# A change to a kernel

A Trainium2 kernel in raw Bass. Each change is traced through the code before it is run; then its result is given, and at the end why.

## The inputs

The reference program's inputs, by name, type and shape:

~~~text
L0_attn_x: float32 [8, 256, 128]
L0_attn_W_in: float32 [256, 128]
L0_attn_W_conv: float32 [128, 1, 4]
L0_attn_b_conv: float32 [128]
L0_attn_W_xproj: float32 [32, 128]
L0_attn_W_dt: float32 [128, 128]
L0_attn_b_dt: float32 [128]
L0_attn_A_log: float32 [128, 16]
L0_attn_ln_gamma: float32 [128]
L0_attn_ln_beta: float32 [128]
L0_attn_W_out: float32 [128, 128]
L0_attn_b_out: float32 [128]
L0_ffn_gate_w: float32 [8, 128]
L0_ffn_gate_up_w: float32 [8, 1024, 128]
L0_ffn_down_w: float32 [8, 128, 512]
~~~

## The kernel

This version passes the check below. Parts that the changes do not touch are left out, as marked.

~~~python
from contextlib import ExitStack
import concourse.bass as bass
from concourse import mybir
ALU = mybir.AluOpType
ACT = mybir.ActivationFunctionType
AX = mybir.AxisListType
F32 = mybir.dt.float32
F32R = mybir.dt.float32r
BF16 = mybir.dt.bfloat16
I32 = mybir.dt.int32
U32 = mybir.dt.uint32
P = 128
B, L, D = 8, 256, 128
T = B * L
C = T // P
GROUPS, GC = 4, C // 4
GT = GC * P
E, F, TOPK = 8, 512, 2
# ... lines 19 to 26 left out
N = 16
TAPS = 4
PAD = TAPS
BLEN = L + PAD
# ... lines 31 to 36 stand in the diff
K_JP1 = K_TILE + C
K_P = K_JP1 + J
K_SEL = K_P + 1
K_COLS = K_SEL + 2 * N
V_BCONV, V_BDT, V_GAMMA, V_BETA, V_CONV = 0, 1, 2, 3, 4
V_ALOG = V_CONV + TAPS
V_COLS = V_ALOG + N
M_INX, M_INZ, M_DT, M_OUT, M_BOUT, M_BC = 0, D, 2 * D, 3 * D, 4 * D, 5 * D
M_GATE = M_BC + BCR
M_COLS = M_GATE + E
assert HEAD + LOOPS * RING == NT - 1
def past(value):
    return not isinstance(value, int) or value > 0
# ... lines 50 to 56 left out
def macaron_block(nc, x_in, experts_in, consts_in, vectors_in, mats_in, out):
    with ExitStack() as ctx:
        def sb(name, shape, dt=F32):
            return ctx.enter_context(nc.sbuf_tensor(name, shape, dt))
        def sem(name):
            return ctx.enter_context(nc.semaphore(name))
        xn_dram = [nc.dram_tensor(f"xn_rows_{l}", (T, D), F32).ap() for l in range(2)]
        y_dram = [nc.dram_tensor(f"expert_rows_{l}", (TOPK * T, D), F32).ap() for l in range(2)]
        ps = ctx.enter_context(nc.psum_tensor("ps", [P, 8, 512], F32))
        consts = sb("consts", [P, K_COLS])
        vectors = sb("vectors", [P, V_COLS])
        mats = sb("mats", [P, M_COLS])
        ident = consts[:, K_IDENT:K_IDENT + P]
# ... lines 70 to 77 left out
        neg_half = sb("neg_half", [P, C])
        conv_rows = sb("conv_rows", [P, TAPS, P])
        conv_w = sb("conv_w", [P, TAPS, P])
        out_g = sb("out_g", [P, P])
        out_w = sb("out_w", [P, P])
        out_c = sb("out_c", [P, P])
        beta_b = sb("beta_b", [P, P])
        neg_a = sb("neg_a", [P, N])
        x = sb("x", [P, C, D])
        xn = sb("xn", [P, C, D])
        xnT = sb("xnT", [P, B, BLEN])
        stats = sb("stats", [P, C, 6])
# ... lines 90 to 95 stand in the diff
        rank = sb("rank", [P, C, E])
        top = sb("top", [P, TOPK, C, E])
# ... lines 98 to 103 left out
        half_w = sb("half_w", [P, TOPK, C])
# ... lines 105 to 132 left out
        gelu = sb("gelu", [P, F])
        hact = sb("hact", [P, F])
# ... lines 135 to 138 left out
        ybuf = staging[:].rearrange("p a b -> p (a b)")[:, 0:3 * 2 * GC * D].rearrange(
            "p (r k c d) -> p r k c d", r=3, k=TOPK, c=GC)
        gate = sb("gate", [P, T])
        delta = xn[:].rearrange("p c d -> p (c d)")
        hc = shared[:, 0:4 * GT].rearrange("p (r t) -> p r t", r=4)
        silu = shared[:, 4 * GT:6 * GT].rearrange("p (r t) -> p r t", r=2)
# ... lines 145 to 151 stand in the diff
        x_loaded = [sem(f"x_loaded_{g}") for g in range(GROUPS)]
        w_loaded = [sem(f"w_loaded_{i}") for i in range(2)]
        w_hi_done, w_lo_done = sem("w_hi_done"), sem("w_lo_done")
        dve_order, act_order, pool_order = sem("dve_order"), sem("act_order"), sem("pool_order")
# ... lines 156 to 162 stand in the diff
        picked_ready, prefix_ready = sem("picked_ready"), sem("prefix_ready")
        onehot_ready, onehot_used = sem("onehot_ready"), sem("onehot_used")
        ids_ready, index_ready = sem("ids_ready"), sem("index_ready")
        gathered = [sem(f"gathered_{r}") for r in range(RING)]
        scattered = [sem(f"scattered_{r}") for r in range(RING)]
        x_turned, xT_hi_done, xT_ready = sem("x_turned"), sem("xT_hi_done"), sem("xT_ready")
        gate_done, gelu_done = sem("gate_done"), sem("gelu_done")
        up_done, hact_done = sem("up_done"), sem("hact_done")
# ... lines 171 to 183 stand in the diff
        yvar_ready, yrstd_ready = sem("yvar_ready"), sem("yrstd_ready")
        stored = sem("stored")
        def spread(ap, axis, shape):
            return ap.unsqueeze(axis).to_broadcast(shape)
        def batch_pair(q):
            return xnT[:, 2 * q:2 * q + 2, PAD:BLEN]
        def grp(g):
            return slice(g * GC, (g + 1) * GC)
        block = ctx.enter_context(nc.Block())
        @block.sync
        def _(sp):
# ... lines 195 to 205 left out
            for l in range(2):
                rows = xn_dram[l].rearrange("(c p) d -> p c d", p=P)
# ... lines 208 to 218 left out
            for g in range(GROUPS):
                sp.wait_ge(x_moved, GROUPS + g + 1)
                sp.dma_start(out[:, grp(g), :], x[:, grp(g), :]).then_inc(stored, 16)
            sp.wait_ge(stored, 16 * GROUPS)
        @block.gpsimd
        def _(pool):
            order = [0]
            def chain(ins):
                order[0] += 1
                ins.then_inc(pool_order, 1)
                pool.wait_ge(pool_order, order[0])
            pool.memset(ones_b[:], 1.0)
            pool.memset(ones_f[:], 1.0)
# ... lines 232 to 241 stand in the diff
                pool.tensor_tensor(w_down[:, e, :, 1, :], staging[:, e % 2, GU:WCOLS].rearrange("p (f d) -> p f d", f=FC),
                                   w_down[:, e, :, 0, :].bitcast(F32), ALU.subtract).then_inc(w_lo_done, 1)
            def ffn(l):
# ... lines 245 to 260 left out
                for g in range(GROUPS):
                    pool.wait_ge(xn_stored[g], 16 * (l + 1))
# ... lines 263 to 268 left out
                        put(t - 2 * RING)
                for t in range(NT - RING, NT):
# ... lines 271 to 290 stand in the diff
                    if not ring_new:
                        pool.wait_ge(hc_summed, k - 3)
                    pool.tensor_tensor(hc[:, n % 4, :], hs[:, n % 4, :], c_row[:, n % 4, :],
                                       ALU.mult).then_inc(hc_ready, 1)
                for n in range(N):
                    step(n, n, n < 4)
                with pool.Fori(1, GROUPS) as q:
# ... lines 298 to 324 stand in the diff
                nc.scalar.copy(w_down[:, e, :, 0, :], staging[:, e % 2, GU:WCOLS].rearrange("p (f d) -> p f d", f=FC)
                               ).then_inc(w_hi_done, 1)
            def ffn(l):
                t0 = l * NT
                act.wait_ge(ldiff_ready, l + 1)
                nc.scalar.activation(e2[:], ldiff[:], ACT.Exp).then_inc(e2_ready, 1)
                def x_hi(t, r):
                    act.wait_ge(x_turned, t0 + t + 1)
                    if past(t0 + t - RING + 1):
                        act.wait_ge(up_done, t0 + t - RING + 1)
                    nc.scalar.copy(xT_hi[:, r, :], ps[:, 0, 0:P]).then_inc(xT_hi_done, 1)
# ... lines 336 to 342 stand in the diff
                    if past(t0 + t - RING + 1):
                        act.wait_ge(down_done, t0 + t - RING + 1)
                    nc.scalar.copy(hT_hi[:, r, :], ps[:, 3, :]).then_inc(hT_hi_done, 1)
                def y_first(t):
# ... lines 347 to 349 left out
                    nc.scalar.copy(ya[:], ps[:, 4, 0:D]).then_inc(ya_done, 1)
                def step(i, r):
                    h_hi(i - 1, (r - 1) % RING)
                    act_gelu(i)
                    if not (isinstance(i, int) and i == NT - 1):
                        x_hi(i + 1, (r + 1) % RING)
                    if not (isinstance(i, int) and i == 1):
                        y_first(i - 2)
# ... lines 358 to 360 left out
                tile_steps(act, step)
                h_hi(NT - 1, (NT - 1) % RING)
# ... lines 363 to 406 stand in the diff
            act.wait_ge(setup_mm, 2)
            nc.scalar.copy(out_w[:], ps[:, 6, 0:P]).then_inc(setup_copied, 1)
            nc.scalar.activation(neg_a[:], vectors[:, V_ALOG:V_ALOG + N], ACT.Exp).then_inc(act_order, 1)
            order[0] += 1
            act.wait_ge(act_order, order[0])
            nc.scalar.mul(neg_a[:], neg_a[:], -1.0).then_inc(act_order, 1)
# ... lines 413 to 448 stand in the diff
                pe.matmul(ps[:, 3, 0:w], tri_b[:], flat, start=True, stop=False)
# ... lines 450 to 459 left out
            def ffn(l):
                t0 = l * NT
                def turn_x(t, r, n):
# ... lines 463 to 465 left out
                    pe.transpose(ps[:, 0, 0:P], xg[:, r, :], ident).then_inc(x_turned, 1)
                def gate_p(t, r):
                    pe.wait_ge(xT_ready, t0 + t + 1)
                    if past(t0 + t):
                        pe.wait_ge(gelu_done, t0 + t)
                    split_product(ps[:, 1, :], xT_hi[:, r, :], xT_lo[:, r, :],
# ... lines 472 to 485 stand in the diff
                    pe.wait_ge(hT_ready, t0 + t + 1)
                    if past(t0 + t):
# ... lines 488 to 507 left out
                def step(i, r):
                    turn_h(i - 1)
                    gate_p(i, r)
                    up_p(i, r)
                    after, before = (r + 1) % RING, (r + 1) % RING
                    if not (isinstance(i, int) and i == NT - 1):
                        n = (i + 1) // RING if isinstance(i, int) else turns_before(i, r)
                        turn_x(i + 1, after, n)
                    if not (isinstance(i, int) and i == 1):
                        down_p(i - 2, before)
                    if not (isinstance(i, int) and i == NT - 1):
                        read_expert(i + 1, after)
# ... lines 520 to 524 left out
                with pe.Fori(0, LOOPS) as m:
                    loop_m[0] = m
                    for u in range(RING):
                        step(m * RING + (HEAD + u), (HEAD + u) % RING)
                step(NT - 1, (NT - 1) % RING)
                turn_h(NT - 1)
# ... lines 531 to 554 stand in the diff
                        pe.wait_ge(bx_ready, k - 1)
                    pe.matmul(ps[:, n % 2, :], sel_b[0:BCR, n:n + 1].to_broadcast([BCR, P]),
                              bc[0:BCR, bass.ds(q * GT, GT)], start=True, stop=True).then_inc(b_spread, 1)
                    if not first:
                        pe.wait_ge(c_copied, k - 1)
                    pe.matmul(ps[:, 2 + n % 2, :], sel_b[0:BCR, N + n:N + n + 1].to_broadcast([BCR, P]),
                              bc[0:BCR, bass.ds(q * GT, GT)], start=True, stop=True).then_inc(c_spread, 1)
                def sum_states(q, n, first):
                    k = q * N + n
                    pe.wait_ge(hc_ready, k + 1)
# ... lines 565 to 574 left out
                with pe.Fori(1, GROUPS - 1) as q:
                    for n in range(N):
                        sum_states(q, n, False)
                        spread_bc(q + (n + LAG) // N, (n + LAG) % N, False)
                for n in range(N):
# ... lines 580 to 600 stand in the diff
            m.then_inc(setup_mm, 1)
            pe.matmul(ps[:, 6, 0:P], consts[:, K_CENTRE:K_CENTRE + P], out_g[:], start=True, stop=True).then_inc(setup_mm, 1)
# ... lines 603 to 611 stand in the diff
        def _(dve):
            order = [0]
            def chain(ins):
# ... lines 615 to 645 stand in the diff
                        i = dve.tensor_tensor(beats[:, :, e, 0:e], lg[:, :, 0:e],
                                              lg[:, :, e:e + 1].to_broadcast([P, C, e]), ALU.is_ge)
# ... lines 648 to 705 left out
            def ffn(l):
                t0 = l * NT
                def x_lo(t, r):
# ... lines 709 to 711 left out
                    dve.tensor_tensor(xT_lo[:, r, :], ps[:, 0, 0:P], xT_hi[:, r, :].bitcast(F32),
                                      ALU.subtract).then_inc(xT_ready, 1)
                def h_act(t):
                    dve.wait_ge(up_done, t0 + t + 1)
# ... lines 716 to 722 stand in the diff
                        dve.wait_ge(down_done, t0 + t - RING + 1)
                    dve.tensor_tensor(hT_lo[:, r, :], ps[:, 3, :], hT_hi[:, r, :].bitcast(F32),
                                      ALU.subtract).then_inc(hT_ready, 1)
                def y_sum(t, r, n):
# ... lines 727 to 729 left out
                    dve.tensor_tensor(ysb[:, r, :], ps[:, 4, D:2 * D], ya[:], ALU.add).then_inc(y_ready, 1)
                def step(i, r, m=None):
                    h_lo(i - 1, (r - 1) % RING)
                    h_act(i)
                    if not (isinstance(i, int) and i == NT - 1):
                        x_lo(i + 1, (r + 1) % RING)
                    if not (isinstance(i, int) and i == 1):
                        n = (i - 2) // RING if m is None else m + (HEAD + (r - HEAD) % RING - 2) // RING
                        y_sum(i - 2, (r - 2) % RING, n)
# ... lines 739 to 746 left out
                step(NT - 1, (NT - 1) % RING)
                h_lo(NT - 1, (NT - 1) % RING)
# ... lines 749 to 831 stand in the diff
            for k in range(TAPS):
                dve.tensor_scalar(conv_rows[:, k, :], mats[:, M_INX:M_INX + D], vectors[:, V_CONV + k:V_CONV + k + 1],
                                  None, ALU.mult)
            dve.tensor_scalar(out_g[:], mats[:, M_OUT:M_OUT + D], vectors[:, V_GAMMA:V_GAMMA + 1], None, ALU.mult)
            dve.tensor_copy(beta_b[:], vectors[:, V_BETA:V_BETA + 1].to_broadcast([P, P])).then_inc(consts_ready, 1)
            route(0)
# ... lines 838 to 846 stand in the diff
                add_experts(1, g)
_INS = ["x_rows", "experts", "consts", "vectors", "mats"]
# ... lines 849 to 887 left out
~~~

## The check

Each version is built for the chip and then run in the instruction-level simulator with its race detector on. The run must end, and the outputs must be finite and agree with the reference within bounds. A version can fail by a data race, a semaphore race, a deadlock, NaN or inf, wrong values, a read of memory that it has not written, or a refusal by the build. The simulator fills memory that was never written with NaN and refuses most reads of bytes that still belong to an earlier tile.

## Change 1, to the kernel above

~~~diff
--- before.py
+++ after.py
@@ -31,6 +31,9 @@
 EPS = 1e-5
 BC_PARTS = 3
 BCR = BC_PARTS * 2 * N
+IN_BANK, Z_BANK, DT_BANK, BC_BANK, DECAY_BANK = 2, 4, 6, 7, 4
+TURN_BANK = (0, 0, 4)
+LOGITS_BANK = (2, 7)
 LAG = 4
 K_IOTA, K_TRI, K_CENTRE, K_IDENT = 0, P, 2 * P, 3 * P
 K_TILE = 4 * P
@@ -90,6 +93,9 @@
         mv = sb("mv", [P, C, 2])
         var_e = sb("var_e", [P, C])
         rstd = sb("rstd", [P, C])
+        yrstd = sb("yrstd", [P, C])
+        var_y = sb("var_y", [P, C])
+        shift = sb("shift", [P, C])
         lg = sb("lg", [P, C, E])
         shared = sb("shared", [P, max(8 * GT, C * E * E + (T // GROUPS) * TOPK + 3 * J * NT // 2)])
         beats = shared[:, 0:C * E * E].rearrange("p (c e o) -> p c e o", c=C, e=E)
@@ -145,7 +151,7 @@
         soft = shared[:, 0:4 * GT]
         c_row = shared[:, 4 * GT:8 * GT].rearrange("p (r t) -> p r t", r=4)
         bc = sb("bc", [P, T], BF16)
-        bc_rest = sb("bc_rest", [P, GT])
+        bc_rest = sb("bc_rest", [2 * 2 * N, GT])
         rings = staging[:].rearrange("p a b -> p (a b)")[:, 0:6 * GT].rearrange("p (r t) -> p r t", r=6)
         bx, hs = rings[:, 0:2], rings[:, 2:6]
         consts_in_s, vectors_in_s, mats_in_s = sem("consts_loaded"), sem("vectors_loaded"), sem("mats_loaded")
@@ -156,7 +162,8 @@
         consts_ready = sem("consts_ready")
         setup_mm, setup_copied = sem("setup_mm"), sem("setup_copied")
         xnT_padded = sem("xnT_padded")
-        var_ready, rstd_ready, xn_ready = sem("var_ready"), sem("rstd_ready"), sem("xn_ready")
+        var_ready, rstd_ready, shift_ready = sem("var_ready"), sem("rstd_ready"), sem("shift_ready")
+        xn_ready = sem("xn_ready")
         xn_turned, xnT_ready = sem("xn_turned"), sem("xnT_ready")
         xn_stored = [sem(f"xn_stored_{g}") for g in range(GROUPS)]
         logits_ready, ldiff_ready, e2_ready = sem("logits_ready"), sem("ldiff_ready"), sem("e2_ready")
@@ -171,13 +178,15 @@
         h_turned, hT_hi_done, hT_ready = sem("h_turned"), sem("hT_hi_done"), sem("hT_ready")
         down_done, ya_done, y_ready = sem("down_done"), sem("ya_done"), sem("y_ready")
         y_loaded = [sem(f"y_loaded_{i}") for i in range(3)]
+        y_scaled = sem("y_scaled")
         x_moved = sem("x_moved")
         xz_done, silu_done, gate_ready = sem("xz_done"), sem("silu_done"), sem("gate_ready")
         proj_done, abs_done, exp_done, log_done = sem("proj_done"), sem("abs_done"), sem("exp_done"), sem("log_done")
         pos_done = sem("pos_done")
         dg_ready, bc_hi_done, bc_rest_done, bc_mid_done, bc_ready = (
             sem("dg_ready"), sem("bc_hi_done"), sem("bc_rest_done"), sem("bc_mid_done"), sem("bc_ready"))
-        cb_added = sem("cb_added")
+        cb_added, decay_padded, delta_ready = sem("cb_added"), sem("decay_padded"), sem("delta_ready")
+        pool_delta_ready, pool_dg_ready = sem("pool_delta_ready"), sem("pool_dg_ready")
         b_spread, c_spread, c_copied, decay_ready = sem("b_spread"), sem("c_spread"), sem("c_copied"), sem("decay_ready")
         bx_ready, h_ready, hc_ready, hc_summed = sem("bx_ready"), sem("h_ready"), sem("hc_ready"), sem("hc_summed")
         yT_ready, y_turned, out_done, out_added = sem("yT_ready"), sem("y_turned"), sem("out_done"), sem("out_added")
@@ -232,10 +241,14 @@
             pool.memset(picked[:, C, :], 0.0)
             pool.memset(xnT[:, :, 0:PAD], 0.0).then_inc(xnT_padded, 1)
             chain(pool.memset(neg_half[:], -0.5))
-            def rsqrt(g, source, value, done):
-                v = slice(g * GC, (g + 1) * GC)
-                pool.wait_ge(source, value)
-                pool.tensor_tensor(rstd[:, v], var_e[:, v], neg_half[:, v], ALU.pow).then_inc(done, 1)
+            def rsqrt(s, g):
+                v = grp(g)
+                pool.wait_ge(var_ready, s * GROUPS + g + 1)
+                pool.tensor_tensor(rstd[:, v], var_e[:, v], neg_half[:, v], ALU.pow).then_inc(rstd_ready, 1)
+            def rsqrt_y(g):
+                v = grp(g)
+                pool.wait_ge(yvar_ready, g + 1)
+                pool.tensor_tensor(yrstd[:, v], var_y[:, v], neg_half[:, v], ALU.pow).then_inc(yrstd_ready, 1)
             def w_rest(e):
                 pool.wait_ge(w_hi_done, e + 1)
                 pool.tensor_tensor(w_lo[:, e, :], staging[:, e % 2, 0:GU], w_hi[:, e, :].bitcast(F32), ALU.subtract)
@@ -271,20 +284,20 @@
                     put(t)
             def mamba():
                 for g in range(GROUPS):
-                    rsqrt(g, var_ready, GROUPS + g + 1, rstd_ready)
+                    rsqrt(1, g)
                 pool.wait_ge(setup_copied, 3)
                 pool.wait_ge(xn_ready, 2 * GROUPS)
                 pool.tensor_tensor(x[:], x[:], spread(out_c[:], 1, [P, C, D]), ALU.add).then_inc(cb_added, 1)
                 pool.wait_ge(cb_added, 1)
-                for q in range(GROUPS):
+                for q in range(2, GROUPS):
                     cols = slice(q * GT, (q + 1) * GT)
-                    pool.wait_ge(bc_rest_done, q + 1)
-                    chain(pool.tensor_copy(bc[32:64, cols], bc_rest[32:64, :]))
-                    pool.tensor_copy(bc[64:96, cols], bc_rest[64:96, :]).then_inc(bc_mid_done, 1)
-                    pool.wait_ge(bc_mid_done, q + 1)
-                    pool.tensor_tensor(bc[64:96, cols], bc_rest[64:96, :], bc[64:96, cols],
-                                       ALU.subtract).then_inc(bc_ready, 1)
-                    pool.wait_ge(bc_ready, q + 1)
+                    pool.wait_ge(log_done, q + 1)
+                    pool.wait_ge(pos_done, q + 1)
+                    pool.tensor_tensor(delta[:, cols], delta[:, cols], soft[:, cols], ALU.add
+                                       ).then_inc(pool_delta_ready, 1)
+                    pool.wait_ge(pool_delta_ready, q - 1)
+                    pool.tensor_tensor(gate[:, cols], gate[:, cols], delta[:, cols], ALU.mult).then_inc(pool_dg_ready, 1)
+                    pool.wait_ge(pool_dg_ready, q - 1)
                 def step(k, n, ring_new):
                     pool.wait_ge(h_ready, k + 1)
                     pool.wait_ge(c_copied, k + 1)
@@ -298,27 +311,40 @@
                     for n in range(N):
                         step(q * N + n, n, False)
             for g in range(GROUPS):
-                rsqrt(g, var_ready, g + 1, rstd_ready)
+                rsqrt(0, g)
             for e in range(E):
                 w_rest(e)
             ffn(0)
             mamba()
+            rsqrt_y(0)
             for g in range(GROUPS):
-                rsqrt(g, yvar_ready, g + 1, yrstd_ready)
-            for g in range(GROUPS):
-                rsqrt(g, var_ready, 2 * GROUPS + g + 1, rstd_ready)
+                if g + 1 < GROUPS:
+                    rsqrt_y(g + 1)
+                rsqrt(2, g)
             ffn(1)
         @block.scalar
         def _(act):
-            def copy_turned(s):
-                for g in range(GROUPS):
-                    copy_group(s, g)
-            def copy_group(s, g):
+            def copy_turned(s, g):
                 act.wait_ge(xn_turned, s * GROUPS + g + 1)
-                nc.scalar.copy(batch_pair(g), ps[:, LNB[s] + g % 2, :].rearrange("p (b t) -> p b t", b=2)
+                nc.scalar.copy(batch_pair(g), ps[:, TURN_BANK[s] + g % 2, :].rearrange("p (b t) -> p b t", b=2)
                                ).then_inc(xnT_ready, 1)
             order = [0]
-            LNB = (0, 4, 4)
+            def normalise(s, g):
+                act.wait_ge(shift_ready, s * GROUPS + g + 1)
+                if s:
+                    act.wait_ge(xn_stored[g], 16)
+                for c in range(g * GC, (g + 1) * GC):
+                    i = nc.scalar.activation(xn[:, c, :], x[:, c, :], ACT.Identity, bias=shift[:, c:c + 1],
+                                             scale=rstd[:, c:c + 1])
+                i.then_inc(xn_ready, 1)
+            def scale_experts(l, g):
+                loads = sum(1 for i in range(l * GROUPS + g + 1) if i % GROUPS % 3 == g % 3)
+                act.wait_ge(y_loaded[g % 3], 16 * TOPK * loads)
+                for k in range(TOPK):
+                    for c in range(GC):
+                        i = nc.scalar.activation(ybuf[:, g % 3, k, c, :], ybuf[:, g % 3, k, c, :], ACT.Copy,
+                                                 scale=half_w[:, k, g * GC + c:g * GC + c + 1])
+                    i.then_inc(y_scaled, 1)
             def split_weights(e):
                 act.wait_ge(w_loaded[e % 2], 16 * (e // 2 + 1))
                 nc.scalar.copy(w_hi[:, e, :], staging[:, e % 2, 0:GU])
@@ -336,7 +362,7 @@
                 def act_gelu(t):
                     act.wait_ge(gate_done, t0 + t + 1)
                     if past(t0 + t):
-                        act.wait_ge(hact_done, t0 + t)
+                        act.wait_ge(hact_done, 2 * (t0 + t))
                     nc.scalar.activation(gelu[:], ps[:, 1, :], ACT.Gelu).then_inc(gelu_done, 1)
                 def h_hi(t, r):
                     act.wait_ge(h_turned, t0 + t + 1)
@@ -363,44 +389,74 @@
                 y_first(NT - 2)
                 y_first(NT - 1)
             def mamba():
-                for q in range(GROUPS):
+                def input_silu(q):
                     act.wait_ge(xz_done, q + 1)
                     if q >= 2:
                         act.wait_ge(gate_ready, q - 1)
-                    nc.scalar.activation(silu[:, q % 2, :], ps[:, q % 2, :], ACT.Silu,
+                    nc.scalar.activation(silu[:, q % 2, :], ps[:, IN_BANK + q % 2, :], ACT.Silu,
                                          bias=vectors[:, V_BCONV:V_BCONV + 1]).then_inc(silu_done, 1)
-                for q in range(GROUPS):
+                def split_bc(q):
                     cols = slice(q * GT, (q + 1) * GT)
                     act.wait_ge(proj_done, q + 1)
-                    nc.scalar.activation(soft[:, cols], ps[:, 4 + q % 2, :], ACT.Abs,
+                    nc.scalar.copy(bc[0:BCR, cols], ps[0:BCR, BC_BANK, :]).then_inc(bc_hi_done, 1)
+                    nc.scalar.activation(soft[:, cols], ps[:, DT_BANK, :], ACT.Abs,
                                          bias=vectors[:, V_BDT:V_BDT + 1]).then_inc(abs_done, 1)
-                    nc.scalar.copy(bc[0:BCR, cols], ps[0:BCR, 6 + q % 2, :]).then_inc(bc_hi_done, 1)
+                    act.wait_ge(bc_rest_done, q + 1)
+                    nc.scalar.copy(bc[0:2 * 2 * N, cols], bc_rest[:]).then_inc(bc_mid_done, 1)
+                scale_experts(0, 0)
+                scale_experts(0, 1)
+                normalise(1, 0)
+                for j in range(GROUPS + 2):
+                    if j < GROUPS:
+                        copy_turned(1, j)
+                    if j + 2 < GROUPS:
+                        scale_experts(0, j + 2)
+                    if j + 1 < GROUPS:
+                        normalise(1, j + 1)
+                    if 1 <= j < GROUPS + 1:
+                        input_silu(j - 1)
+                    if j >= 2:
+                        split_bc(j - 2)
                 act.wait_ge(abs_done, GROUPS)
                 nc.scalar.activation(soft, soft, ACT.Exp, scale=-1.0).then_inc(exp_done, 1)
                 act.wait_ge(exp_done, 1)
                 for q in range(GROUPS):
                     cols = slice(q * GT, (q + 1) * GT)
                     nc.scalar.activation(soft[:, cols], soft[:, cols], ACT.Ln, bias=1.0).then_inc(log_done, 1)
-                def step(q, n, first):
-                    k = q * N + n
+                def decay(q, n):
+                    from_delta = delta[:, bass.ds(q * GT, GT)].rearrange("p (b t) -> p b t", b=2)[:, :, 1:L]
+                    to = ps[:, DECAY_BANK + n % 2, :].rearrange("p (b t) -> p b t", b=2)[:, :, 1:L]
+                    nc.scalar.activation(to, from_delta, ACT.Exp, scale=neg_a[:, n:n + 1]).then_inc(decay_ready, 1)
+                def copy_c(k, n, first, ring_new):
+                    act.wait_ge(c_spread, k + 1)
+                    if not ring_new:
+                        act.wait_ge(hc_ready, k - 3)
                     if not first:
-                        act.wait_ge(h_ready, k - 1)
-                        if past(k - 3):
-                            act.wait_ge(hc_ready, k - 3)
-                    act.wait_ge(c_spread, k + 1)
+                        act.wait_ge(h_ready, k)
                     nc.scalar.copy(c_row[:, n % 4, :], ps[:, 2 + n % 2, :]).then_inc(c_copied, 1)
-                    nc.scalar.activation(ps[:, 4 + n % 2, :], delta[:, bass.ds(q * GT, GT)], ACT.Exp,
-                                         scale=neg_a[:, n:n + 1]).then_inc(decay_ready, 1)
-                act.wait_ge(dg_ready, GROUPS)
+                act.wait_ge(decay_padded, 1)
+                act.wait_ge(delta_ready, 1)
+                decay(0, 0)
                 for n in range(N):
-                    step(0, n, n < 2)
-                with act.Fori(1, GROUPS) as q:
+                    if n == N - 1:
+                        act.wait_ge(delta_ready, 2)
+                        act.wait_ge(pool_delta_ready, 2)
+                    copy_c(n, n, n < 1, n < 4)
+                    decay((n + 1) // N, (n + 1) % N)
+                with act.Fori(1, GROUPS - 1) as q:
                     for n in range(N):
-                        step(q, n, False)
-            split_weights(0)
-            split_weights(1)
-            copy_turned(0)
-            for e in range(2, E):
+                        copy_c(q * N + n, n, False, False)
+                        decay(q + (n + 1) // N, (n + 1) % N)
+                for n in range(N):
+                    copy_c((GROUPS - 1) * N + n, n, False, False)
+                    if n + 1 < N:
+                        decay(GROUPS - 1, n + 1)
+            for g in range(GROUPS + 1):
+                if g < GROUPS:
+                    normalise(0, g)
+                if g:
+                    copy_turned(0, g - 1)
+            for e in range(E):
                 split_weights(e)
             act.wait_ge(setup_mm, 1)
             nc.scalar.copy(conv_w[:].rearrange("p a b -> p (a b)"), ps[:, 5, :]).then_inc(setup_copied, 1)
@@ -413,36 +469,39 @@
             order[0] += 1
             act.wait_ge(act_order, order[0])
             ffn(0)
-            copy_turned(1)
             mamba()
-            copy_turned(2)
+            for g in range(GROUPS + 1):
+                if g < GROUPS:
+                    normalise(2, g)
+                if g:
+                    copy_turned(2, g - 1)
             ffn(1)
+            for g in range(GROUPS):
+                scale_experts(1, g)
         @block.tensor
         def _(pe):
-            LNB = (0, 4, 4)
-            def turn_group(s):
-                for g in range(GROUPS):
-                    pe.wait_ge(xn_ready, s * GROUPS + g + 1)
-                    if g >= 2:
-                        pe.wait_ge(xnT_ready, s * GROUPS + g - 1)
-                    for c in range(GC):
-                        t = pe.transpose(ps[:, LNB[s] + g % 2, c * P:(c + 1) * P], xn[:, g * GC + c, :], ident)
-                    t.then_inc(xn_turned, 1)
+            def turn_group(s, g):
+                pe.wait_ge(xn_ready, s * GROUPS + g + 1)
+                if g >= 2:
+                    pe.wait_ge(xnT_ready, s * GROUPS + g - 1)
+                for c in range(GC):
+                    t = pe.transpose(ps[:, TURN_BANK[s] + g % 2, c * P:(c + 1) * P], xn[:, g * GC + c, :], ident)
+                t.then_inc(xn_turned, 1)
             gu_hi, gu_lo = (w[:].rearrange("p e w -> p (e w)") for w in (w_hi, w_lo))
             dn_hi_lo = w_down[:].rearrange("p e f s d -> p (e f s d)")
             def split_product(acc, x_hi, x_lo, w_cols):
                 pe.matmul(acc, x_hi, gu_hi[:, w_cols], start=True, stop=False)
                 pe.matmul(acc, x_hi, gu_lo[:, w_cols], start=False, stop=False)
                 return pe.matmul(acc, x_lo, gu_hi[:, w_cols], start=False, stop=True)
+            def logits(l, g):
+                pe.wait_ge(xnT_ready, 2 * l * GROUPS + g + 1)
+                for c in range(GC):
+                    at = 2 * g + c // 2, PAD + (c % 2) * P
+                    m = pe.matmul(ps[:, LOGITS_BANK[l], (g * GC + c) * E:(g * GC + c + 1) * E],
+                                  xnT[:, at[0], at[1]:at[1] + P], mats[:, M_GATE:M_GATE + E],
+                                  start=True, stop=True)
+                m.then_inc(logits_ready, 1)
             def route(l):
-                for g in range(GROUPS):
-                    pe.wait_ge(xnT_ready, 2 * l * GROUPS + g + 1)
-                    for c in range(GC):
-                        at = 2 * g + c // 2, PAD + (c % 2) * P
-                        m = pe.matmul(ps[:, 2, (g * GC + c) * E:(g * GC + c + 1) * E],
-                                      xnT[:, at[0], at[1]:at[1] + P], mats[:, M_GATE:M_GATE + E],
-                                      start=True, stop=True)
-                m.then_inc(logits_ready, 1)
                 pe.wait_ge(picked_ready, l + 1)
                 flat = picked[:].rearrange("p c e -> p (c e)")
                 w = (C + 1) * E
@@ -472,14 +531,15 @@
                                   bass.ds(expert(r) * GU, F)).then_inc(gate_done, 1)
                 def up_p(t, r):
                     if past(t0 + t):
-                        pe.wait_ge(hact_done, t0 + t)
+                        pe.wait_ge(hact_done, 2 * (t0 + t))
                     split_product(ps[:, 2, :], xT_hi[:, r, :], xT_lo[:, r, :],
                                   bass.ds(expert(r) * GU + F, F)).then_inc(up_done, 1)
                 def turn_h(t):
-                    pe.wait_ge(hact_done, t0 + t + 1)
                     if past(t0 + t):
                         pe.wait_ge(hT_ready, t0 + t)
                     for f in range(FC):
+                        if f % 2 == 0:
+                            pe.wait_ge(hact_done, 2 * (t0 + t) + f // 2 + 1)
                         m = pe.transpose(ps[:, 3, f * P:(f + 1) * P], hact[:, f * P:(f + 1) * P], ident)
                     m.then_inc(h_turned, 1)
                 def down_p(t, r):
@@ -531,24 +591,32 @@
                 down_p(NT - 2, (NT - 2) % RING)
                 down_p(NT - 1, (NT - 1) % RING)
             def mamba():
-                for q in range(GROUPS):
+                def through_w_in(q):
                     if q >= 2:
                         pe.wait_ge(gate_ready, q - 1)
                     pe.wait_ge(xnT_ready, GROUPS + q + 1)
                     for k in range(TAPS):
-                        pe.matmul(ps[:, q % 2, :], conv_w[:, k, :], xnT[:, 2 * q:2 * q + 2, PAD - TAPS + 1 + k:PAD - TAPS + 1 + k + L],
+                        start = PAD - TAPS + 1 + k
+                        pe.matmul(ps[:, IN_BANK + q % 2, :], conv_w[:, k, :], xnT[:, 2 * q:2 * q + 2, start:start + L],
                                   start=(k == 0), stop=(k == TAPS - 1))
-                    pe.matmul(ps[:, 2 + q % 2, :], mats[:, M_INZ:M_INZ + D], batch_pair(q),
+                    pe.matmul(ps[:, Z_BANK + q % 2, :], mats[:, M_INZ:M_INZ + D], batch_pair(q),
                               start=True, stop=True).then_inc(xz_done, 1)
-                for q in range(GROUPS):
+                def through_w_dt(q):
                     cols = slice(q * GT, (q + 1) * GT)
                     pe.wait_ge(gate_ready, q + 1)
-                    if q >= 2:
-                        pe.wait_ge(pos_done, q - 1)
-                        pe.wait_ge(bc_rest_done, q - 1)
-                    pe.matmul(ps[:, 4 + q % 2, :], mats[:, M_DT:M_DT + D], gate[:, cols], start=True, stop=True)
-                    pe.matmul(ps[0:BCR, 6 + q % 2, :], mats[:, M_BC:M_BC + BCR], gate[:, cols],
+                    if q:
+                        pe.wait_ge(abs_done, q)
+                        pe.wait_ge(pos_done, q)
+                    pe.matmul(ps[0:BCR, BC_BANK, :], mats[:, M_BC:M_BC + BCR], gate[:, cols], start=True, stop=True)
+                    pe.matmul(ps[:, DT_BANK, :], mats[:, M_DT:M_DT + D], gate[:, cols],
                               start=True, stop=True).then_inc(proj_done, 1)
+                for j in range(GROUPS + 2):
+                    if j < GROUPS:
+                        turn_group(1, j)
+                    if 1 <= j < GROUPS + 1:
+                        through_w_in(j - 1)
+                    if j >= 2:
+                        through_w_dt(j - 2)
                 def spread_bc(q, n, first):
                     k = q * N + n
                     if not first:
@@ -580,21 +648,30 @@
                     sum_states(GROUPS - 1, n, False)
                     if n + LAG < N:
                         spread_bc(GROUPS - 1, n + LAG, False)
-                for q in range(GROUPS):
-                    pe.wait_ge(yT_ready, q + 1)
-                    if q >= 2:
-                        pe.wait_ge(out_added, q - 1)
-                    for c in range(GC):
-                        m = pe.transpose(ps[:, q % 2, c * P:(c + 1) * P], xnT[:, 2 * q + c // 2, PAD + (c % 2) * P:PAD + (c % 2) * P + P], ident)
-                    m.then_inc(y_turned, 1)
-                    for c in range(GC):
-                        m = pe.matmul(ps[:, 2 + q % 2, c * P:(c + 1) * P], xnT[:, 2 * q + c // 2, PAD + (c % 2) * P:PAD + (c % 2) * P + P],
-                                      out_w[:], start=True, stop=True)
-                    m.then_inc(out_done, 1)
+                for j in range(GROUPS + 3):
+                    if j < GROUPS:
+                        pe.wait_ge(yT_ready, j + 1)
+                        if j >= 2:
+                            pe.wait_ge(out_added, j - 1)
+                        y_chunks = [xnT[:, 2 * j + c // 2, PAD + (c % 2) * P:PAD + (c % 2 + 1) * P] for c in range(GC)]
+                        for c in range(GC):
+                            m = pe.transpose(ps[:, j % 2, c * P:(c + 1) * P], y_chunks[c], ident)
+                        m.then_inc(y_turned, 1)
+                        for c in range(GC):
+                            m = pe.matmul(ps[:, 2 + j % 2, c * P:(c + 1) * P], y_chunks[c], out_w[:], start=True, stop=True)
+                        m.then_inc(out_done, 1)
+                    if 2 <= j < GROUPS + 2:
+                        turn_group(2, j - 2)
+                    if j >= 3:
+                        logits(1, j - 3)
             expert_reg = [pe.alloc_register(f"expert_{r}") for r in range(RING)]
             pe.wait_ge(consts_in_s, 16)
-            turn_group(0)
+            turn_group(0, 0)
             pe.wait_ge(mats_in_s, 16)
+            for g in range(1, GROUPS):
+                turn_group(0, g)
+                logits(0, g - 1)
+            logits(0, GROUPS - 1)
             pe.wait_ge(consts_ready, 1)
             for k in range(TAPS):
                 m = pe.transpose(ps[:, 5, k * P:(k + 1) * P], conv_rows[:, k, :], ident)
@@ -603,9 +680,7 @@
             pe.matmul(ps[:, 7, 0:P], beta_b[:], mats[:, M_OUT:M_OUT + D], start=True, stop=True).then_inc(setup_mm, 1)
             route(0)
             ffn(0)
-            turn_group(1)
             mamba()
-            turn_group(2)
             route(1)
             ffn(1)
         @block.vector
@@ -615,31 +690,23 @@
                 order[0] += 1
                 ins.then_inc(dve_order, 1)
                 dve.wait_ge(dve_order, order[0])
-            def statistics(rows, g, ready_sem):
+            def statistics(rows, g, ready_sem, var=var_e):
                 for c in range(GC):
                     i = dve.bn_stats(stats[:, g * GC + c, :], rows(c))
                 chain(i)
                 for c in range(GC):
                     i = dve.bn_aggr(mv[:, g * GC + c, :], stats[:, g * GC + c, :])
                 chain(i)
-                dve.tensor_scalar(var_e[:, grp(g)], mv[:, grp(g), 1], EPS, None, ALU.add).then_inc(ready_sem, 1)
-            def normalise(s, arrive):
-                for g in range(GROUPS + 1):
-                    if g < GROUPS:
-                        arrive(g)
-                        statistics(lambda c: x[:, g * GC + c, :], g, var_ready)
-                    if g >= 1:
-                        h = g - 1
-                        dve.wait_ge(rstd_ready, s * GROUPS + h + 1)
-                        if s:
-                            dve.wait_ge(xn_stored[h], 16)
-                        for c in range(h * GC, (h + 1) * GC):
-                            i = dve.tensor_scalar(xn[:, c, :], x[:, c, :], mv[:, c, 0:1], rstd[:, c:c + 1],
-                                                  ALU.subtract, ALU.mult)
-                        i.then_inc(xn_ready, 1)
+                dve.tensor_scalar(var[:, grp(g)], mv[:, grp(g), 1], EPS, None, ALU.add).then_inc(ready_sem, 1)
+            def input_statistics(g):
+                statistics(lambda c: x[:, g * GC + c, :], g, var_ready)
+            def mean_shift(s, g):
+                dve.wait_ge(rstd_ready, s * GROUPS + g + 1)
+                dve.scalar_tensor_tensor(out=shift[:, grp(g)], in0=mv[:, grp(g), 0], scalar=-1.0, in1=rstd[:, grp(g)],
+                                         op0=ALU.mult, op1=ALU.mult).then_inc(shift_ready, 1)
             def route(l):
-                dve.wait_ge(logits_ready, l + 1)
-                chain(dve.tensor_copy(lg[:].rearrange("p c e -> p (c e)"), ps[:, 2, 0:C * E]))
+                dve.wait_ge(logits_ready, (l + 1) * GROUPS)
+                chain(dve.tensor_copy(lg[:].rearrange("p c e -> p (c e)"), ps[:, LOGITS_BANK[l], 0:C * E]))
                 dve.memset(shared[:, 0:C * E * E].rearrange("p (c o) -> p c o", c=C)[:, :, 0:E * E:E + 1], 0.0)
                 for e in range(E):
                     if e:
@@ -716,7 +783,8 @@
                     dve.wait_ge(gelu_done, t0 + t + 1)
                     if past(t0 + t):
                         dve.wait_ge(h_turned, t0 + t)
-                    dve.tensor_tensor(hact[:], ps[:, 2, :], gelu[:], ALU.mult).then_inc(hact_done, 1)
+                    for half in (slice(0, F // 2), slice(F // 2, F)):
+                        dve.tensor_tensor(hact[:, half], ps[:, 2, half], gelu[:, half], ALU.mult).then_inc(hact_done, 1)
                 def h_lo(t, r):
                     dve.wait_ge(hT_hi_done, t0 + t + 1)
                     if past(t0 + t - RING + 1):
@@ -749,83 +817,123 @@
                 y_sum(NT - 2, (NT - 2) % RING, (NT - 2) // RING)
                 y_sum(NT - 1, (NT - 1) % RING, (NT - 1) // RING)
             def add_experts(l, g):
-                loads = sum(1 for i in range(l * GROUPS + g + 1) if i % GROUPS % 3 == g % 3)
-                dve.wait_ge(y_loaded[g % 3], 16 * TOPK * loads)
                 for k in range(TOPK):
-                    for c in range(GC):
-                        at = g * GC + c
-                        i = dve.scalar_tensor_tensor(out=x[:, at, :], in0=ybuf[:, g % 3, k, c, :],
-                                                     scalar=half_w[:, k, at:at + 1], in1=x[:, at, :],
-                                                     op0=ALU.mult, op1=ALU.add)
+                    dve.wait_ge(y_scaled, TOPK * (l * GROUPS + g) + k + 1)
+                    i = dve.tensor_tensor(x[:, grp(g), :], x[:, grp(g), :], ybuf[:, g % 3, k], ALU.add)
                     if k == 0:
                         chain(i)
                 i.then_inc(x_moved, 1)
                 dve.wait_ge(x_moved, l * GROUPS + g + 1)
             def mamba():
-                for q in range(GROUPS):
+                def gate_product(q):
                     dve.wait_ge(silu_done, q + 1)
-                    dve.tensor_tensor(gate[:, q * GT:(q + 1) * GT], ps[:, 2 + q % 2, :], silu[:, q % 2, :],
+                    dve.tensor_tensor(gate[:, q * GT:(q + 1) * GT], ps[:, Z_BANK + q % 2, :], silu[:, q % 2, :],
                                       ALU.mult).then_inc(gate_ready, 1)
-                for q in range(GROUPS):
+                def split_bc(q):
                     cols = slice(q * GT, (q + 1) * GT)
                     dve.wait_ge(bc_hi_done, q + 1)
-                    if q:
-                        dve.wait_ge(bc_ready, q)
-                    dve.tensor_tensor(bc_rest[32:64, :], ps[32:64, 6 + q % 2, :], bc[32:64, cols], ALU.subtract)
-                    dve.tensor_tensor(bc_rest[64:96, :], ps[64:96, 6 + q % 2, :], bc[64:96, cols],
+                    dve.tensor_tensor(bc_rest[:], ps[0:2 * 2 * N, BC_BANK, :], bc[0:2 * 2 * N, cols],
                                       ALU.subtract).then_inc(bc_rest_done, 1)
                     dve.wait_ge(abs_done, q + 1)
-                    dve.tensor_scalar(delta[:, cols], ps[:, 4 + q % 2, :], vectors[:, V_BDT:V_BDT + 1], 0.0,
+                    dve.tensor_scalar(delta[:, cols], ps[:, DT_BANK, :], vectors[:, V_BDT:V_BDT + 1], 0.0,
                                       ALU.add, ALU.max).then_inc(pos_done, 1)
-                for q in range(GROUPS):
+                    dve.wait_ge(bc_mid_done, q + 1)
+                    dve.tensor_tensor(bc[0:2 * N, cols], bc_rest[0:2 * N, :], bc[0:2 * N, cols],
+                                      ALU.subtract).then_inc(bc_ready, 1)
+                for g in range(2):
+                    add_experts(0, g)
+                    input_statistics(g)
+                mean_shift(1, 0)
+                for j in range(GROUPS + 2):
+                    if j + 2 < GROUPS:
+                        add_experts(0, j + 2)
+                        input_statistics(j + 2)
+                    if j + 1 < GROUPS:
+                        mean_shift(1, j + 1)
+                    if 1 <= j < GROUPS + 1:
+                        gate_product(j - 1)
+                    if j == GROUPS:
+                        for bank in range(2):
+                            i = dve.memset(ps[:, DECAY_BANK + bank, 0:GT:L], 0.0)
+                        i.then_inc(decay_padded, 1)
+                    if j >= 2:
+                        split_bc(j - 2)
+                for q in range(2):
                     cols = slice(q * GT, (q + 1) * GT)
                     dve.wait_ge(log_done, q + 1)
-                    chain(dve.tensor_tensor(delta[:, cols], delta[:, cols], soft[:, cols], ALU.add))
+                    dve.tensor_tensor(delta[:, cols], delta[:, cols], soft[:, cols], ALU.add).then_inc(delta_ready, 1)
+                    dve.wait_ge(delta_ready, q + 1)
                     dve.tensor_tensor(gate[:, cols], gate[:, cols], delta[:, cols], ALU.mult).then_inc(dg_ready, 1)
                 def y_add(q):
                     dve.wait_ge(hc_summed, (q + 1) * N)
                     at = xnT[:, bass.ds(q * 2, 2), PAD:BLEN]
                     dve.tensor_tensor(at, ps[:, 6, :].rearrange("p (b t) -> p b t", b=2), at,
                                       ALU.add).then_inc(yT_ready, 1)
-                def step(q, n, first):
-                    k = q * N + n
-                    dve.wait_ge(b_spread, k + 1)
+                def b_times_input(q, n):
+                    dve.wait_ge(b_spread, q * N + n + 1)
                     dve.tensor_tensor(bx[:, n % 2, :], ps[:, n % 2, :], gate[:, bass.ds(q * GT, GT)],
                                       ALU.mult).then_inc(bx_ready, 1)
+                def scan(q, n, first):
+                    k = q * N + n
                     dve.wait_ge(bx_ready, k + 1)
                     dve.wait_ge(decay_ready, k + 1)
-                    if not first and past(k - 3):
+                    if not first:
                         dve.wait_ge(hc_ready, k - 3)
-                    for b in range(2):
-                        t = slice(b * L, (b + 1) * L)
-                        i = dve.tensor_tensor_scan(hs[:, n % 4, t], ps[:, 4 + n % 2, t], bx[:, n % 2, t], 0.0,
-                                                   ALU.mult, ALU.add)
-                    i.then_inc(h_ready, 1)
-                dve.wait_ge(dg_ready, GROUPS)
+                    dve.tensor_tensor_scan(hs[:, n % 4, :], ps[:, DECAY_BANK + n % 2, :], bx[:, n % 2, :], 0.0,
+                                           ALU.mult, ALU.add).then_inc(h_ready, 1)
+                dve.wait_ge(dg_ready, 1)
+                b_times_input(0, 0)
                 for n in range(N):
-                    step(0, n, n < 2)
-                with dve.Fori(1, GROUPS) as q:
+                    if n == N - 1:
+                        dve.wait_ge(dg_ready, 2)
+                        dve.wait_ge(pool_dg_ready, 2)
+                    b_times_input((n + 1) // N, (n + 1) % N)
+                    scan(0, n, n < 4)
+                with dve.Fori(1, GROUPS - 1) as q:
                     for n in range(N):
-                        step(q, n, False)
-                        if n == 2:
+                        b_times_input(q + (n + 1) // N, (n + 1) % N)
+                        scan(q, n, False)
+                        if n == 1:
                             y_add(q - 1)
+                for n in range(N):
+                    if n + 1 < N:
+                        b_times_input(GROUPS - 1, n + 1)
+                    scan(GROUPS - 1, n, False)
+                    if n == 1:
+                        y_add(GROUPS - 2)
                 y_add(GROUPS - 1)
-                dve.wait_ge(cb_added, 1)
-                for q in range(GROUPS):
+                def y_statistics(q):
                     dve.wait_ge(y_turned, q + 1)
-                    statistics(lambda c: ps[:, q % 2, c * P:(c + 1) * P], q, yvar_ready)
+                    statistics(lambda c: ps[:, q % 2, c * P:(c + 1) * P], q, yvar_ready, var_y)
+                def add_output(q):
                     dve.wait_ge(yrstd_ready, q + 1)
                     dve.wait_ge(out_done, q + 1)
                     for c in range(GC):
                         at = q * GC + c
                         i = dve.scalar_tensor_tensor(out=x[:, at, :], in0=ps[:, 2 + q % 2, c * P:(c + 1) * P],
-                                                     scalar=rstd[:, at:at + 1], in1=x[:, at, :],
+                                                     scalar=yrstd[:, at:at + 1], in1=x[:, at, :],
                                                      op0=ALU.mult, op1=ALU.add)
                     i.then_inc(out_added, 1)
+                    dve.wait_ge(out_added, q + 1)
+                dve.wait_ge(cb_added, 1)
+                y_statistics(0)
+                for q in range(GROUPS):
+                    if q + 1 < GROUPS:
+                        y_statistics(q + 1)
+                    add_output(q)
+                    input_statistics(q)
+                    if q >= 1:
+                        mean_shift(2, q - 1)
+                mean_shift(2, GROUPS - 1)
             dve.wait_ge(consts_in_s, 16)
             dve.tensor_copy(tri_b[:], consts[:, K_TRI:K_TRI + P])
             dve.tensor_copy(sel_b[:], consts[:, K_SEL:K_SEL + 2 * N])
-            normalise(0, lambda g: dve.wait_ge(x_loaded[g], 16))
+            for g in range(GROUPS):
+                dve.wait_ge(x_loaded[g], 16)
+                input_statistics(g)
+                if g:
+                    mean_shift(0, g - 1)
+            mean_shift(0, GROUPS - 1)
             dve.wait_ge(mats_in_s, 16)
             dve.wait_ge(vectors_in_s, 16)
             dve.wait_ge(xnT_padded, 1)
@@ -838,9 +946,7 @@
             dve.wait_ge(setup_mm, 3)
             dve.tensor_tensor(out_c[:], ps[:, 7, 0:P], mats[:, M_BOUT:M_BOUT + D], ALU.add).then_inc(setup_copied, 1)
             ffn(0)
-            normalise(1, lambda g: add_experts(0, g))
             mamba()
-            normalise(2, lambda g: dve.wait_ge(out_added, g + 1))
             route(1)
             ffn(1)
             for g in range(GROUPS):
~~~

### Trace

1. Hunks in order:
 - Bank constants.
 - New `yrstd`, `var_y`, `shift`, each [P, 16]; `bc_rest` becomes 64 partitions.
 - New semaphores: `shift_ready`, `y_scaled`, `decay_padded`, `delta_ready`, `pool_delta_ready`, `pool_dg_ready`.
 - Pool: `rsqrt` is split, the bc work leaves, and delta and gate for q=2,3 arrive.
 - ACT takes normalisation, expert scaling, the mid part of bc and a shifted decay/copy loop.
 - `hact_done` counts two per tile.
 - PE interleaves turns, logits and projections.
 - DVE gets `mean_shift`, one 512-long scan, zeroed decay columns and an interleaved tail.

2. Space: three tiles of 64 B per partition add 192 B. `bc_rest` frees no bytes. The growth is small and the total cannot be formed.

3. Does the reversed bc split still sum to the value? Rows 0:96 get hi. `bc_rest` is value minus hi on 0:64. ACT writes mid to `bc[0:64]`. DVE writes `bc_rest[0:32] - bc[0:32]`. So rows 64:96 hold hi, 32:64 mid and 0:32 low. The selector is unchanged, and three shares sum as before. The waits `bc_hi_done`, `bc_rest_done`, `bc_mid_done` order each rewrite; starts are at partition 0. `bc_ready` still reaches 4.

4. Are DT bank 6 and BC bank 7 reused safely with one copy each? `through_w_dt(q)` waits `abs_done` q and `pos_done` q. ACT reads bank 7 before its abs, and DVE reads it before pos; both are FIFO. ACT reads bank 6 in abs while DVE reads bank 7, and pos waits `abs_done`. No collision.

5. Mamba head by hand. ACT: scale 0, scale 1, normalise 0, then j=0: turned 0, scale 2, normalise 1. DVE: add 0, add 1, shift 0, then add 2, shift 1. Turned 0 needs PE `turn_group(1, 0)` at `xn_ready` 5, already given. At j=1, scale 3 needs slot 0 reloaded; its consumer `x_moved` 1 is past. Normalise 2 needs the shift DVE emits before `gate_product(0)`. At j=2 `split_bc(0)` needs `proj_done` 1, which needs `gate_ready` 1. At j=5 the last split finds `proj_done` 4. No cycle.

6. Does delta, which aliases xn, overwrite live xn? Columns q*512 are xn group q. `split_bc(q)` writes them after `proj_done` q+1, two stages behind `turn_group(1, q)`. Closed. Pool's `x += out_c` waits `xn_ready` 8, after ACT's reads of x.

7. Soft is `shared[0:4GT]`, silu is 4GT:6GT: disjoint while interleaved. Pool's hc overwrites soft only after `h_ready` 1, behind DVE's q=0,1 reads and Pool's own q=2,3 reads. `c_row` follows DVE's silu reads through `delta_ready` 1.

8. Who zeroes the scan boundary? `ps[:, DECAY_BANK + bank, 0:GT:L]` sets columns 0 and 256 of banks 4 and 5. These are Z banks too; the memset at j=4 follows `gate_product(3)`, the last Z read, on DVE. ACT waits `decay_padded` and thereafter writes only 1:L. The scan multiplies by 0 at 256, so the second batch restarts.

9. Are 64 decays and 64 products made? Each is 1+16+32+15 = 64. `copy_c(k)` waits `h_ready` k, so `decay(k+1)` enters a bank whose scan(k-1) is finished. For k=0 there is no earlier scan. Middle, k=20: `h_ready` 20, then decay 21 in bank 5 while scan 20 reads bank 4. At n=15, ACT waits `delta_ready` 2 and `pool_delta_ready` 2, DVE waits `dg_ready` 2 and `pool_dg_ready` 2; these cover groups 1 to 3. `c_row` waits `hc_ready` k-3, and so do the `hs` slots.

10. Can DVE hang at b(k+1) before scan k? It needs `spread(k+1)`, which follows `sum_states(k-3)`, needing scan k-3: past. At q=1, n=1 `y_add(0)` waits `hc_summed` 16; scans reached 17, b reached 18, and spread 18 follows sum 14. PE can finish sum 15 with no later DVE work. Last: `y_add(2)`, then `y_add(3)` at 64. The bank 6 guard and the PE wait before the first spread are in lines 565 to 574, left out.

11. Is pos visible to the DVE add on delta? The Trainium skill's VectorE page says its drain does not make a same-engine read-after-write safe. PE's q=3 projection waited `pos_done` 3, and `log_done` follows `abs_done` 4, so groups 0 and 1 are covered. Pool waits `pos_done` itself for 2 and 3.

12. Tail: DVE y_stat 0, 1, output 0, input 0, y_stat 2, output 1, input 1, shift 0. PE j=2 needs `out_added` 1, gives `y_turned` 3, then waits `xn_ready` 9, which follows shift 0. j=3 gives `y_turned` 4 for q=2. Pool's order y0, y1, r0, y2, r1 matches. `mv` of a group is rewritten only after `var_y` is made, and y_stat(q+1) is another group. Logits in bank 7 and turns in 4, 5 avoid y banks 0 to 3. ACT overwrites xnT pair g after PE's turn at j=g+2, past the y reads.

13. FFN: halves raise `hact_done` to 2(t0+t)+2. Transposes f=0,1 wait for +1, f=2,3 for +2; gelu and up wait 2(t0+t). `hact` is rewritten only after `h_turned` t0+t.

14. Expert scaling: the `y_loaded[0]` thresholds are 32, 64, 96, 128. `y_scaled` 2(4l+g)+k+1 matches two increments per group, and DVE reads follow it. `half_w` is made in left-out DVE lines, and ACT reaches scaling after work depending on DVE. The [P, 1] scale is a legal activation operand. Normalise gives x*rstd - mean*rstd, the old value; for s=2 `xn_stored` 16 suffices, since delta's readers are finished.

15. Startup: PE `turn_group(0, 1)` now sits behind `mats_in_s`, and ACT splits weights after turning. Whether SP loads mats before a weight load that waits on a split is in left-out lines 195 to 205; nothing printed makes a cycle. Otherwise normalise 0, 1, copy 0 matches turn 0, 1, logits 0. `logits_ready` reaches 4 and 8, and DVE waits those values.

16. No printed line yields a fault. The riskiest new access is the decay write two steps ahead in banks 4 and 5, closed by `act.wait_ge(h_ready, k)`. The remaining doubt is the hidden load order and builder operand checks. The forecast is a pass.

Verdict before the run: it passes the check (chance of passing: 82 in 100).

### Result

The version failed with a data race.

~~~text
RaceCondition: Single-core race (core 0)
WRITE(bc_rest) without proper synchronization with prior op READ(bc_rest) which is DVE instruction #353, but this WRITE is only synchronized with DVE instructions through #352.
Prior Instruction I-4611 : DVE TensorTensor wait:S[bc_mid_done]>=1 out=[dt.bfloat16@bc_set:[[2048, 32], [1, 512]]] in=[dt.float32@bc_rest_set:[[512, 32], [1, 512]], dt.bfloat16@bc_set:[[2048, 32], [1, 512]]] op=AluOpType.subtract  update:S[bc_ready]++1
Current Instruction I-4615 : DVE TensorTensor wait:S[bc_hi_done]>=2 out=[dt.float32@bc_rest_set:[[512, 64], [1, 512]]] in=[dt.float32@ps_set+3584:[[4096, 64], [1, 512]], dt.bfloat16@bc_set+512:[[2048, 64], [1, 512]]] op=AluOpType.subtract  update:S[bc_rest_done]++1
~~~

## Trying a fix

DVE instruction #353, the prior op, is the subtraction that reads `bc_rest` and raises `bc_ready` to 1. The current write fills all 64 partitions of `bc_rest` for q=1, waits only for `bc_hi_done` 2, and is ordered behind DVE through #352. Change 1 removed `dve.wait_ge(bc_ready, q)`; `bc_mid_done` q covers only ACT's read. A repair must supply completion of the last reader, which `bc_ready` q signals.

Two printed places share the slip. The memset of banks 4 and 5 directly follows `gate_product(3)`, which reads bank 5: it needs `gate_ready` 4. `b_times_input` for k+1 reuses the `bx` slot that scan k-1, issued just before it, reads, while `bx_ready` k covers only product k-1: it needs `h_ready` k.

~~~diff
--- before.py
+++ after.py
@@ -833,4 +833,6 @@
                     cols = slice(q * GT, (q + 1) * GT)
                     dve.wait_ge(bc_hi_done, q + 1)
+                    if q:
+                        dve.wait_ge(bc_ready, q)
                     dve.tensor_tensor(bc_rest[:], ps[0:2 * 2 * N, BC_BANK, :], bc[0:2 * 2 * N, cols],
                                       ALU.subtract).then_inc(bc_rest_done, 1)
@@ -854,4 +856,5 @@
                         gate_product(j - 1)
                     if j == GROUPS:
+                        dve.wait_ge(gate_ready, GROUPS)
                         for bank in range(2):
                             i = dve.memset(ps[:, DECAY_BANK + bank, 0:GT:L], 0.0)
@@ -872,4 +875,6 @@
                 def b_times_input(q, n):
                     dve.wait_ge(b_spread, q * N + n + 1)
+                    if past(q * N + n - 1):
+                        dve.wait_ge(h_ready, q * N + n - 1)
                     dve.tensor_tensor(bx[:, n % 2, :], ps[:, n % 2, :], gate[:, bass.ds(q * GT, GT)],
                                       ALU.mult).then_inc(bx_ready, 1)
~~~

Each added wait asks for a count that earlier DVE instructions supply, so none can create a cycle: `bc_ready` q, `gate_ready` 4, and `h_ready` k before product k+1. Together they order the rewrites of `bc_rest`, bank 5 and `bx` behind their last readers. No space or increment changes. The remaining risk is another hazard that the first failure hid, perhaps against a guard in left-out lines; a pass is the likelier result. Chance of passing: 77 in 100.

The patched version passed the check.

The run confirms the three waits together. Neither the `gate_ready` wait nor the `h_ready` wait was tested alone, so neither is proven necessary; the patched version was not run on a chip. The patch cures the fault and keeps the change's split and interleaving. It gives up product k+1 starting before scan k-1 has completed. "issued just before it" fails for the scan at n=1 from q=1 on: `y_add` lies between that scan and the next product.

## Why change 1 failed

The deciding rule, shown by the message, is that DVE program order alone does not count as synchronisation: the wait must reach the completion of the last reader. Before the change that reader was on Pool, and `if q: dve.wait_ge(bc_ready, q)` covered it. The restored wait is met only when the reader has completed, so it is a real order and does not merely silence the check.

On a chip harm looks unlikely. The Trainium skill describes the Vector queue as strict FIFO and says that the next op waits for the pipe to empty, and here a whole product lies between. Its measured stale cases are reads after writes; it gives no measurement for this write after read, and it says that an op which is not held starts earlier. Not run on a chip.

The trace in hindsight. Step 3 went wrong. It said that `bc_hi_done`, `bc_rest_done`, `bc_mid_done` "order each rewrite", but checked only the rewrites of `bc`, never the reuse of `bc_rest` by the next group. The removed `bc_ready` wait and the reader now on DVE were both printed.

Step 8 closed the zeroing with "the last Z read, on DVE" and named no wait for its completion. The patched version adds one; this was likely a second report, but no run showed it.

Step 9 never followed the two `bx` slots. Formerly each scan's `bx_ready` wait covered the scan before it, because the product was issued between the two. Now that wait reaches only the product issued before the preceding scan. The patched version keeps two slots and makes product k wait for `h_ready` at k-1. Step 11 applied the same-engine caution to one read after write only. Step 16 said that no printed line yields a fault, but the lines that yield this one are printed.

To carry over. When work moves onto the engine that later overwrites its input, or same-engine steps are reordered, find for every reused buffer a semaphore wait or an explicit drain that covers its last reader. This checker does not accept DVE program order as that wait.
